# A change to a kernel

A Trainium2 kernel in raw Bass. Each change is traced through the code before it is run; then its result is given, and at the end why.

## The inputs

From the reference program:

~~~python
kernel_name = 'mk_adaln_d2_jaxref_r8_9ab8e8'
~~~

The reference program's inputs, by name, type and shape:

~~~text
L0_attn_x: float32 [2, 512, 512]
L0_attn_wq: float32 [512, 512]
L0_attn_wk: float32 [512, 128]
L0_attn_wv: float32 [512, 128]
L0_attn_wo: float32 [512, 512]
L0_ffn_A_w: float32 [512, 512]
L0_ffn_B_w: float32 [512, 512]
L0_ffn_Wq_w: float32 [16, 512]
L0_ffn_keys: float32 [64, 16]
L0_c: float32 [2, 512]
L0_wmod: float32 [512, 3072]
L1_attn_codes_attn: int32 [4, 512, 512]
L1_attn_scales_attn: float32 [4, 512, 8]
L1_attn_codes_gu: int32 [2, 1792, 512]
L1_attn_scales_gu: float32 [2, 1792, 8]
L1_attn_codes_down: int32 [512, 1792]
L1_attn_scales_down: float32 [512, 28]
L1_attn_lora_A_h: float32 [6, 16, 512]
L1_attn_lora_A_down: float32 [16, 1792]
L1_attn_lora_B_attn: float32 [4, 512, 16]
L1_attn_lora_B_gu: float32 [2, 1792, 16]
L1_attn_lora_B_down: float32 [512, 16]
L1_ffn_gate_q: int32 [1792, 512]
L1_ffn_gate_absmax: float32 [14336]
L1_ffn_up_q: int32 [1792, 512]
L1_ffn_up_absmax: float32 [14336]
L1_ffn_down_q: int32 [512, 1792]
L1_ffn_down_absmax: float32 [14336]
L1_c: float32 [2, 512]
L1_wmod: float32 [512, 3072]
~~~

## The kernel

This version passes the check below. Parts that the changes do not touch are left out, as marked.

~~~python
from contextlib import ExitStack
import numpy as np
import concourse.bass as bass
from concourse import mybir
F32 = mybir.dt.float32
F32R = mybir.dt.float32r
BF16 = mybir.dt.bfloat16
I32 = mybir.dt.int32
ALU = mybir.AluOpType
ACT = mybir.ActivationFunctionType
AX_X = mybir.AxisListType.X
P = 128
B, S, D = 2, 512, 512
T = B * S
NT = T // P
TB = S // P
KC = D // P
HEADS, GROUPS = 32, 8
HD = D // HEADS
REP = HEADS // GROUPS
KVW = GROUPS * HD
EXPERTS, RANK, TOPK = 64, 8, 16
ROUTER = 16
MLP = 1792
MC = MLP // P
LR = 16
EPS = 1e-5
MASKED = -1e30
COLS = [0, 1, 3, 4]
FIRST = [0, 1]
OTHER_ROWS = [(0, j) for j in range(2, 6)] + [(1, j) for j in range(6)]
RAMP = [
# ... lines 33 to 41 left out
PLANES = [7, 1, 2, 3, 4, 5, 6]
PW = 1024
LBW = 256
N_QKV, N_O = 6, 2
GU0, DN0 = 8, 22
GU1, DN1 = 29, 43
PIECES = 50
PIECES_AT = {2: (0, 1), 5: (2,), 7: (3,), 10: (4,), 12: (5,)}
STACKS = 3
RING = 3
AHEAD = 3
HEADS0_AT = [40, 44, 48, 52]
def ramp_at(n):
    if not 0 <= n < B * GROUPS * TB or n % 4 == 3:
        return None
    return divmod(n // 4 * 3 + n % 4, 8)
PROJECTIONS = [key for b in range(B) for key in [("q", b, h) for h in range(REP)] + [("vt", b), ("k", b), ("v", b)]]
def row_after(i):
    return OTHER_ROWS[i:i + 1]
def column_after(i):
    return [row for row in (row_after(i - 1) if i else []) if row[1] in COLS]
def job_list():
    jobs = []
    def mod(layer, js):
        for j in js:
            jobs.append((("modrow", layer, j), 0))
        for j in js:
            jobs.append((("modcol", layer, j), 0))
    def gates(name):
        for b in range(B):
            jobs.append(((name, b), 0))
    def norm(n):
        for b in range(B):
            for c in range(KC):
                jobs.append((("norm", n, b, c), 1))
# ... lines 77 to 125 left out
def build(nc, a, out):
    jobs = job_list()
    J = {key: n for n, (key, _) in enumerate(jobs)}
    CAST = {}
# ... lines 130 to 132 left out
    with ExitStack() as ctx:
        def sem(name):
            return ctx.enter_context(nc.semaphore(name))
# ... lines 136 to 138 left out
        def sb(name, shape, dt, where=None):
            size = int(np.prod(shape[1:])) * (2 if dt == BF16 else 4)
            if where is None:
                where = at[0]
                at[0] = (where + size + 31) // 32 * 32
            return nc.alloc_sbuf_tensor_at(name, shape, dt, offset=where)
        X = sb("X", [P, NT, D], F32)
        MR = sb("MR", [P, D], F32)
        gab0 = at[0]
        GAB = sb("GAB", [P, B, D], F32)
        MCOL = sb("MCOL", [P, 2, 4, KC, B], F32)
# ... lines 150 to 157 left out
        CT = sb("CT", [P, 2, KC, B], F32)
        ST6 = sb("ST6", [P, NT, 6], F32)
        MV = sb("MV", [P, NT, 2], F32)
        RS = sb("RS", [P, NT], F32)
        SD = sb("SD", [P, NT], F32)
        MX = sb("MX", [P, 2, REP], F32)
        MG = sb("MG", [P, 3, REP], F32)
        HH = sb("HH", [P, KC, T], F32R)
        HL = sb("HL", [P, KC, T], F32R)
        dec0 = at[0]
        CODE = sb("CODE", [P, 2, PW], I32)
        SCALE = sb("SCALE", [P, 2, PW], F32)
        PL = sb("PL", [P, 3, PW], F32)
        ACC = sb("ACC", [P, 2, PW], F32)
        wf0 = at[0]
        WF = sb("WF", [P, 2, PW + LBW], F32)
        R0 = at[0]
        K = 1024
        WM = sb("WM", [P, 3, KC, D], F32, dec0)
        WQKVF = sb("WQKVF", [P, KC, D + 2 * KVW], F32, dec0 + 24 * K)
        WQKVH = sb("WQKVH", [P, KC, D + 2 * KVW], F32R, R0 + 48 * K)
        WQKVL = sb("WQKVL", [P, KC, D + 2 * KVW], F32R, R0 + 60 * K)
        SCT = sb("SCT", [P, 2, KC, 32], F32, wf0)
        MRT = sb("MRT", [P, 2, D], F32, gab0)
        MRG = sb("MRG", [P, 4, D], F32, dec0 + 24 * K)
        GR = sb("GR", [P, D], F32, R0 + 72 * K)
        VT = sb("VT", [P, S], F32, R0 + 74 * K)
        FH = sb("FH", [P, KC, T], F32R, R0)
        FL = sb("FL", [P, KC, T], F32R, R0 + 16 * K)
        KH = sb("KH", [P, T], F32R, R0 + 32 * K)
        KL = sb("KL", [P, T], F32R, R0 + 36 * K)
        V = sb("V", [P, NT, GROUPS, 2, HD], F32, R0 + 40 * K)
        QS = sb("QS", [P, STACKS, REP, S], F32R, R0 + 76 * K)
        KS = sb("KS", [P, STACKS, S], F32R, dec0 + 40 * K)
        PT = sb("PT", [P, 2, TB, REP, P], F32, R0 + 48 * K)
        DG = sb("DG", [P, 2, REP, P], F32R, R0 + 64 * K)
        OT = sb("OT", [P, 2, S], F32, R0 + 68 * K)
        WT = [sb("WT0", [P, PW], F32, R0 + 72 * K), sb("WT1", [P, PW], F32, wf0)]
        NUM = sb("NUM", [P, KC, T], F32, dec0 - 32 * K)
        DEN = sb("DEN", [P, KC, T], F32, dec0 - 16 * K)
        WOF = sb("WOF", [P, KC, D], F32, dec0)
        ATF = sb("ATF", [P, KC, D], F32, dec0 + 8 * K)
        BTF = sb("BTF", [P, KC, D], F32, dec0 + 16 * K)
        WOH = sb("WOH", [P, KC, D], F32R, R0 + 48 * K)
        WOL = sb("WOL", [P, KC, D], F32R, R0 + 56 * K)
        ATH = sb("ATH", [P, KC, D], F32R, R0 + 64 * K)
        ATL = sb("ATL", [P, KC, D], F32R, R0 + 72 * K)
        BTH = sb("BTH", [P, KC, D], F32R, R0 + 80 * K)
        BTL = sb("BTL", [P, KC, D], F32R, R0 + 88 * K)
        RQF = sb("RQF", [P, KC, P], F32, wf0)
        RQH = sb("RQH", [P, KC, P], F32R, wf0 + 2 * K)
        RQL = sb("RQL", [P, KC, P], F32R, wf0 + 4 * K)
        KEYS = sb("KEYS", [ROUTER, EXPERTS], F32, wf0 + 6 * K)
        RQ = sb("RQ", [ROUTER, T], F32, R0)
        SCO = sb("SCO", [P, NT, EXPERTS], F32, R0 + 4 * K)
        SC1 = sb("SC1", [P, NT, EXPERTS], F32, R0 + 6 * K)
        SC2 = sb("SC2", [P, NT, EXPERTS], F32, R0 + 8 * K)
        EX = sb("EX", [P, NT, EXPERTS], F32, R0 + 10 * K)
        T8 = sb("T8", [P, NT, 2, 8], F32, R0 + 12 * K)
        NMX = sb("NMX", [P, NT], F32, R0 + 13 * K)
        SUM = sb("SUM", [P, NT], F32, R0 + 13 * K + 64)
        RSUM = sb("RSUM", [P, NT], F32, R0 + 13 * K + 128)
        GATE = sb("GATE", [P, NT, EXPERTS], F32, R0 + 96 * K)
        WSQ = sb("WSQ", [P, 2, PW], F32, R0 + 32 * K)
        WSO = sb("WSO", [P, 2, PW], F32, R0 + 56 * K)
        WQH = sb("WQH", [P, KC, D], F32R, R0 + 48 * K)
        WQL = sb("WQL", [P, KC, D], F32R, R0 + 56 * K)
        W2H = sb("W2H", [P, KC, D], F32R, R0 + 64 * K)
        W2L = sb("W2L", [P, KC, D], F32R, R0 + 72 * K)
        TL = sb("TL", [P, T], F32R, R0 + 86 * K)
        LF = sb("LF", [P, KC * P + D], F32, wf0)
        LQ = sb("LQ", [P, 2, KC * P + D], F32R, R0 + 32 * K)
        LOA = sb("LOA", [P, 2, KC * P], F32R, R0 + 80 * K)
        LOB = sb("LOB", [P, 2, D], F32R, R0 + 90 * K)
        LGA = sb("LGA", [P, 2, KC * P], F32R, R0 + 94 * K)
        X1T = sb("X1T", [P, S], F32, R0 + 44 * K)
        HID = sb("HID", [P, MC, T], F32, R0)
        WRH = sb("WRH", [P, RING, PW + LBW], F32R, R0 + 56 * K)
        WRL = sb("WRL", [P, RING, PW + LBW], F32R, R0 + 71 * K)
        SG = sb("SG", [P, 2, S], F32, R0 + 90 * K)
        TDH = sb("TDH", [P, T], F32R, R0 + 86 * K)
        TDL = sb("TDL", [P, T], F32R, R0 + 90 * K)
        LDBF = sb("LDBF", [P, D], F32, R0 + 96 * K)
        LDA = sb("LDA", [P, MC, 2 * LR], F32, R0 + 98 * K)
        LDBH = sb("LDBH", [P, D], F32R, R0 + 94 * K)
        LDBL = sb("LDBL", [P, D], F32R, R0 + 96 * K)
        assert R0 + 100 * K <= nc.sbuf_usable_end, (R0, nc.sbuf_usable_end)
        XN = [sb(f"XN{n}", [P, 4, D], F32, R0 + off * K) for n, off in enumerate((40, 40, 40, 0))]
        PS = ctx.enter_context(nc.psum_tensor("PS", [P, 8, 512], F32))
        def bank(key):
            return J[key] % 8
# ... lines 249 to 253 left out
        s_wqkv = sem("wqkv_loaded")
# ... lines 255 to 264 left out
        s_wqkvh = sem("wqkv_rounded")
        s_wqkvl = sem("wqkv_split")
# ... lines 267 to 288 left out
        s_ex = sem("router_exponentials_ready")
        s_code = [sem(f"codes_loaded_{i}") for i in range(2)]
        s_scale = [sem(f"scales_loaded_{i}") for i in range(2)]
        s_plane = sem("ramps_ready")
        s_used = sem("ramps_added")
        s_r0 = sem("first_ramps_ready")
        s_wf = sem("pieces_scaled")
        s_wh = sem("pieces_rounded")
        s_wl = sem("pieces_split")
        s_lora = [sem(f"lora_loaded_{i}") for i in range(3)]
        s_ldw = sem("lora_down_loaded")
        s_ph = sem("projection_weights_rounded")
        s_pl = sem("projection_weights_split")
        s_sg = sem("silu_ready")
        s_hsh = sem("hidden_rounded")
        s_hsl = sem("hidden_split")
# ... lines 305 to 314 left out
        class Chain:
            def __init__(self, eng, s):
                self.eng, self.s, self.n = eng, s, 0
            def __call__(self, ins):
                self.n += 1
                ins.then_inc(self.s, 1)
                self.eng.wait_ge(self.s, self.n)
        block = ctx.enter_context(nc.Block())
        GU_START = {0: GU0, 1: GU1}
        DN_START = {0: DN0, 1: DN1}
        HS_N = {0: 0, 1: MC}
        def slot(p):
            return (p - GU0) % RING
        def ring_no(p):
            return p - GU0 + 1
        def STC(n):
            return n * (TB * (TB + 1) // 2)
        def load_piece(sp, p):
            if p == 0:
                sp.wait_ge(s_mm, J["modrow", 1, 5] + 1)
            if p == N_QKV:
                sp.wait_ge(s_w0l, 1)
                sp.wait_ge(s_w0p, 3)
            if p >= 2:
                sp.wait_ge(s_plane, 7 * (p - 1))
                sp.wait_ge(s_r0, p - 1)
            sp.dma_start(CODE[:, p % 2], a["CODES"][p]).then_inc(s_code[p % 2], 16)
            if p >= 2:
                sp.wait_ge(s_wf, p - 1)
            for half in range(2):
                sp.dma_start(SCALE[64 * half:64 * half + 64, p % 2],
                             a["SCALES"][p, half:half + 1, :].to_broadcast([64, PW])).then_inc(s_scale[p % 2], 16)
# ... lines 347 to 352 left out
        def scale_loads(p):
            n = sum(2 + (GU0 <= q < DN0) for q in range(p % 2, p + 1, 2))
            return 16 * n
        def o_ramps(t):
            return [divmod(8 * N_QKV + 2 * t + i, 8) for i in range(2)]
        def projection_ramps(i):
            jobs_n = 2 * B * (KC + 1)
            first, last = (8 * AHEAD * x // jobs_n for x in (i, i + 1))
            return [divmod(8 * GU0 + step, 8) for step in range(first, last)]
# ... lines 362 to 377 left out
        def move_out(sp, n):
            b, g = divmod(n, GROUPS)
            sp.wait_ge(s_ot, n + 1)
            rows = slice(HD * g, HD * g + HD)
            cols = slice(b * S, b * S + S)
            for h in range(REP):
                sp.dma_start(NUM[rows, h, cols], OT[32 * h:32 * h + HD, n % 2]).then_inc(s_num[n % 2], 16)
                sp.dma_start(DEN[rows, h, cols], OT[32 * h + HD:32 * h + 32, n % 2]).then_inc(s_num[n % 2], 16)
        def copy_heads(act, n):
            act.wait_ge(s_pv, TB * (n + 1))
            if n >= 2:
                act.wait_ge(s_num[n % 2], 128 * (n // 2))
            nc.scalar.activation(OT[:, n % 2], PS[:, 7], ACT.Copy).then_inc(s_ot, 1)
        def weights_used(eng, p):
            for n in range(2):
                if GU_START[n] <= p < DN_START[n]:
                    eng.wait_ge(s_mm, J["gu", n, p - GU_START[n], B - 1, 1] + 1)
                elif DN_START[n] <= p < DN_START[n] + MC // 2:
                    hidden_used(eng, n, 2 * (p - DN_START[n]) + 1)
        def hidden_used(eng, n, k):
            if k < MC - 1:
                eng.wait_ge(s_hsu, (MC - 1) * n + k + 1)
            else:
                eng.wait_ge(s_mm, J["down", n, NT - 1] + 1)
        def tile_transposed(eng, u):
            g, ti = divmod(u, TB)
            if ti < TB - 1:
                eng.wait_ge(s_xnu, (TB - 1) * g + ti + 1)
            else:
                eng.wait_ge(s_mm, J["norm", g // B, g % B, KC - 1] + 1)
        def by_vector(n, k):
            return n == 1 and k % 2 == 1
        def hidden_is_split(eng, n, k):
            if by_vector(n, k):
                eng.wait_ge(s_hsv, k // 2 + 1)
            else:
                eng.wait_ge(s_hsl, MC * n + k + 1 if n == 0 else MC + k // 2 + 1)
        @block.sync
        def _(sp):
            sp.dma_start(CT[:], a["CT"]).then_inc(s_c, 16)
            for l in range(2):
                for j in range(6):
                    n = 6 * l + j
                    if n == len(FIRST):
                        sp.dma_start(WQKVF[:, :, 0:D], a["WQ"].rearrange("(c p) n -> p c n", p=P)).then_inc(s_wqkv, 16)
                    if n >= 3:
                        key = ("modrow", (n - 3) // 6, (n - 3) % 6)
                        sp.wait_ge(s_mm, J[key] + 1)
                    sp.dma_start(WM[:, n % 3], a[f"WM{l}"].rearrange("(c p) n -> p c n", p=P)[:, :, j * D:(j + 1) * D]
                                 ).then_inc(s_wm[n % 3], 16)
            for n in range(B * GROUPS + STACKS):
                if n >= STACKS:
                    move_out(sp, n - STACKS)
                if n < B * GROUPS:
                    load_stack(sp, n)
                for p in PIECES_AT.get(n, ()):
                    load_piece(sp, p)
                if n == B * GROUPS + STACKS - 2:
                    sp.wait_ge(s_wf, N_QKV)
                    sp.dma_start(WOF[:], a["WO"].rearrange("(c p) n -> p c n", p=P)).then_inc(s_wo, 16)
            for dst, name in ((ATF, "AT"), (BTF, "BT")):
                sp.dma_start(dst[:], a[name].rearrange("(c p) n -> p c n", p=P)).then_inc(s_l0w, 16)
            for p in range(N_QKV, PIECES):
                load_piece(sp, p)
            sp.wait_ge(s_out, 16 * NT)
        @block.gpsimd
        def _(pool):
# ... lines 445 to 453 left out
            def scale_piece(p):
                pool.wait_ge(s_used, 7 * (p + 1))
                pool.wait_ge(s_scale[p % 2], scale_loads(p))
                acc, sc = ACC[:, p % 2], SCALE[:, p % 2]
                if p < N_QKV:
                    dst = WT[p] if p < 2 else acc
                    if p < 2:
                        nc.gpsimd.tensor_tensor(dst[:], acc, sc, ALU.mult).then_inc(s_wf, 1)
                    else:
                        link(nc.gpsimd.tensor_tensor(acc, acc, sc, ALU.mult))
                elif p < GU0:
                    if p == N_QKV:
                        pool.wait_ge(s_mm, J["wo", NT - 1] + 1)
                    nc.gpsimd.tensor_tensor(WSO[:, p - N_QKV], acc, sc, ALU.mult).then_inc(s_wf, 1)
                else:
                    if p < GU0 + 2:
                        pool.wait_ge(s_pl, 5)
                    else:
                        pool.wait_ge(s_wl, ring_no(p) - 2)
                    nc.gpsimd.tensor_tensor(WF[:, p % 2, 0:PW], acc, sc, ALU.mult).then_inc(s_wf, 1)
            def add_piece(p):
                if p < 2:
                    return
                pool.wait_ge(s_wf, p)
                if p >= 4:
                    for i in range(STACKS):
                        pool.wait_ge(s_qks[i], 128 * len(range(i, B * GROUPS, STACKS)))
                dst = WT[p % 2][:] if p < 4 else WSQ[:, p % 2]
                nc.gpsimd.tensor_tensor(dst, WT[p % 2][:], ACC[:, p % 2], ALU.add).then_inc(s_wf, 1)
# ... lines 483 to 505 left out
            for i, (dst, raw, high) in enumerate(((RQL, RQF, RQH), (ATL, ATF, ATH), (BTL, BTF, BTH))):
                pool.wait_ge(s_w0h, i + 2)
                nc.gpsimd.tensor_tensor(dst[:], raw[:], high[:], ALU.subtract).then_inc(s_w0p, 1)
            for p in range(N_QKV, GU0):
                scale_piece(p)
            pool.wait_ge(s_ph, 1)
            nc.gpsimd.tensor_tensor(W2L[:].rearrange("p c n -> p (c n)"), WSO[:].rearrange("p a n -> p (a n)"),
                                    W2H[:].rearrange("p c n -> p (c n)"), ALU.subtract).then_inc(s_pl, 1)
            pool.wait_ge(s_ph, 2)
            pool.wait_ge(s_pl, 1)
            nc.gpsimd.tensor_tensor(WQL[:].rearrange("p c n -> p (c n)"), WSQ[:].rearrange("p a n -> p (a n)"),
                                    WQH[:].rearrange("p c n -> p (c n)"), ALU.subtract).then_inc(s_pl, 1)
            def split_piece(p):
                w = PW + (LBW if GU0 <= p < DN0 else 0)
                pool.wait_ge(s_wh, ring_no(p))
                nc.gpsimd.tensor_tensor(WRL[:, slot(p), 0:w], WF[:, p % 2, 0:w], WRH[:, slot(p), 0:w], ALU.subtract
                                        ).then_inc(s_wl, 1)
            def step(p):
                if p < PIECES:
                    scale_piece(p)
                if GU0 <= p - 1 < PIECES:
                    split_piece(p - 1)
            def hidden_split(n, k):
                i = HS_N[n] + k
                pool.wait_ge(s_hsh, i + 1)
                nc.gpsimd.tensor_tensor(HL[:, k % 4], HID[:, k], HH[:, k % 4], ALU.subtract).then_inc(s_hsl, 1)
            for p in range(GU0, GU0 + AHEAD):
                step(p)
            for n in range(2):
                for m in range(MC):
                    step(GU_START[n] + m + AHEAD)
                for k in range(2):
                    if not by_vector(n, k):
                        hidden_split(n, k)
                for i in range(MC // 2):
                    for k in (2 * i + 2, 2 * i + 3):
                        if k < MC and not by_vector(n, k):
                            hidden_split(n, k)
                    step(DN_START[n] + i + AHEAD)
        @block.scalar
        def _(act):
# ... lines 547 to 550 left out
            for dst, name in ((negid, "NEGID"), (identB, "IDENTB"), (maskB, "MASKB"), (sel, "SEL"), (sumsel, "SUMSEL")):
                act.dma_start(dst[:], a[name]).then_inc(s_const, 16)
            act.dma_start(WQKVF[:, :, D:D + KVW], a["WK"].rearrange("(c p) n -> p c n", p=P)).then_inc(s_wqkv, 16)
            act.dma_start(WQKVF[:, :, D + KVW:], a["WV"].rearrange("(c p) n -> p c n", p=P)).then_inc(s_wqkv, 16)
            act.wait_ge(s_c, 16)
            act.wait_ge(s_sct, 1)
            nc.scalar.activation(SCT[:, :, :, 0:B], CT[:], ACT.Silu).then_inc(s_silu, 1)
            act.wait_ge(s_ident, 16)
            nc.scalar.activation(identR[:], ident[:], ACT.Copy).then_inc(s_silu, 1)
            nc.scalar.activation(onesR[:], ident[:], ACT.Identity, scale=0.0, bias=1.0).then_inc(s_silu, 1)
            act.wait_ge(s_wqkv, 48)
            nc.scalar.activation(WQKVH[:], WQKVF[:], ACT.Copy).then_inc(s_wqkvh, 1)
            def deviations(n, b):
                act.wait_ge(s_var, 2 * n + b + 1)
                tiles = slice(b * TB, (b + 1) * TB)
                nc.scalar.activation(SD[:, tiles], MV[:, tiles, 1], ACT.Sqrt, bias=EPS).then_inc(s_sd, 1)
            def norm_round(n, b):
                layer, v = divmod(n, 2)
                for c in range(KC):
                    if (b, c) == (0, 0):
                        act.wait_ge(s_mc, n + 1)
                    act.wait_ge(s_mm, J["norm", n, b, c] + 1)
                    for dst, done in ((HH[:, c, b * S:(b + 1) * S], s_cast), (XN[n][:, 2 + c % 2], s_whole)):
                        if done is s_whole:
                            act.wait_ge(s_free, J["norm", n, b, c] - 1)
                        nc.scalar.activation(dst, PS[:, bank(("norm", n, b, c))], ACT.Identity,
                                             scale=MCOL[:, layer, 2 * v + 1, c, b:b + 1],
                                             bias=MCOL[:, layer, 2 * v, c, b:b + 1]).then_inc(done, 1)
            def norm(n):
                for b in range(B):
                    deviations(n, b)
                    norm_round(n, b)
            norm(0)
            for b in range(B):
                cols = slice(b * S, (b + 1) * S)
                for h in range(REP):
                    act.wait_ge(s_mm, J["q", b, h] + 1)
                    nc.scalar.activation(FH[:, h, cols], PS[:, bank(("q", b, h))], ACT.Copy).then_inc(s_cast, 1)
                act.wait_ge(s_mm, J["k", b] + 1)
                nc.scalar.activation(KH[:, cols], PS[:, bank(("k", b))], ACT.Copy).then_inc(s_cast, 1)
            def plane(p, i):
                n = 7 * p + i
                if i == 0:
                    act.wait_ge(s_code[p % 2], 16 * (p // 2 + 1))
                if n >= 3:
                    act.wait_ge(s_used, n - 2)
                r = PLANES[i]
                nc.scalar.activation(PL[:, n % 3], CODE[:, p % 2], ACT.Relu, scale=RAMP[r][0], bias=RAMP[r][1]
                                     ).then_inc(s_plane, 1)
            def planes(p):
                for i in range(7):
                    plane(p, i)
            def round_heads(b, h):
                act.wait_ge(s_div, b * REP + h + 1)
                nc.scalar.activation(FH[:, h, b * S:(b + 1) * S], NUM[:, h, b * S:(b + 1) * S], ACT.Copy
                                     ).then_inc(s_oh, 1)
# ... lines 607 to 639 left out
            nc.scalar.activation(ATH[:], ATF[:], ACT.Copy).then_inc(s_w0h, 1)
            nc.scalar.activation(BTH[:], BTF[:], ACT.Copy).then_inc(s_w0h, 1)
            norm(1)
            for t in range(NT):
                act.wait_ge(s_nmx, t + 1)
                nc.scalar.activation(EX[:, t], SCO[:, t], ACT.Exp, bias=NMX[:, t:t + 1]).then_inc(s_ex, 1)
            def round_piece(p):
                w = PW + (LBW if GU0 <= p < DN0 else 0)
                act.wait_ge(s_wf, p + 1)
                if GU0 <= p < DN0:
                    act.wait_ge(s_scale[p % 2], scale_loads(p))
                if p < GU0 + RING:
                    if p == GU0:
                        act.wait_ge(s_mm, J["o", B - 1, KC - 1] + 1)
                else:
                    weights_used(act, p - RING)
                nc.scalar.activation(WRH[:, slot(p), 0:w], WF[:, p % 2, 0:w], ACT.Copy).then_inc(s_wh, 1)
            for t in range(NT):
                act.wait_ge(s_mm, J["zt", t] + 1)
                nc.scalar.activation(FH[:, :, t * P:(t + 1) * P],
                                     PS[:, bank(("zt", t))].rearrange("p (c k) -> p c k", c=KC), ACT.Copy
                                     ).then_inc(s_cast, 1)
                for p, i in o_ramps(t):
                    if i > 0:
                        plane(p, i - 1)
            act.wait_ge(s_mm, J["z", NT - 1] + 1)
            act.wait_ge(s_wf, GU0)
            nc.scalar.activation(W2H[:].rearrange("p c n -> p (c n)"), WSO[:].rearrange("p a n -> p (a n)"),
                                 ACT.Copy).then_inc(s_ph, 1)
            nc.scalar.activation(WQH[:].rearrange("p c n -> p (c n)"), WSQ[:].rearrange("p a n -> p (a n)"),
                                 ACT.Copy).then_inc(s_ph, 1)
            act.dma_start(LF[:], a["LQKV"]).then_inc(s_lora[0], 16)
            norm(2)
            act.wait_ge(s_pl, 2)
            act.wait_ge(s_lora[0], 16)
            nc.scalar.activation(LQ[:, 0], LF[:], ACT.Copy).then_inc(s_ph, 1)
            act.wait_ge(s_pl, 3)
            act.dma_start(LF[:], a["LO"]).then_inc(s_lora[1], 16)
            act.wait_ge(s_lora[1], 16)
            nc.scalar.activation(LOA[:, 0], LF[:, 0:KC * P], ACT.Copy).then_inc(ch_act, 1)
            nc.scalar.activation(LOB[:, 0], LF[:, KC * P:], ACT.Copy).then_inc(s_ph, 1)
            act.wait_ge(s_pl, 4)
            act.dma_start(LF[:, 0:KC * P], a["LGA"]).then_inc(s_lora[2], 16)
            act.wait_ge(s_lora[2], 16)
            nc.scalar.activation(LGA[:, 0], LF[:, 0:KC * P], ACT.Copy).then_inc(s_ph, 1)
            def round_inner(key):
                act.wait_ge(s_mm, J[key] + 1)
                nc.scalar.activation(TL[:, key[1] * S:(key[1] + 1) * S], PS[:, bank(key)], ACT.Copy).then_inc(s_cast, 1)
            def ride(i):
                for p, step in projection_ramps(i):
                    if step > 0:
                        plane(p, step - 1)
# ... lines 692 to 708 left out
            def step(p):
                if GU0 + AHEAD <= p < PIECES:
                    planes(p)
                if GU0 <= p - 1 < PIECES:
                    round_piece(p - 1)
            def round_hidden(n, k):
                i = HS_N[n] + k
                if k < 4:
                    act.wait_ge(s_mm, J["gu", n, MC - 1, B - 1, 1] + 1)
                    if n == 0:
                        act.wait_ge(s_x1u, k + 1)
                else:
                    hidden_used(act, n, k - 4)
                act.wait_ge(s_free, J["gu", n, k, B - 1, 1] + 1)
                nc.scalar.activation(HH[:, k % 4], HID[:, k], ACT.Copy).then_inc(s_hsh, 1)
# ... lines 724 to 760 left out
        def _(dve):
            link = Chain(dve, ch_dve)
            def mod_row(l, j):
                dst = MRT[:, COLS.index(j) % 2] if j in COLS else MRG[:, 2 * l + j // 3]
                dve.wait_ge(s_mm, J["modrow", l, j] + 1)
                if j in COLS and (l, j) not in ((0, 0), (0, 1)):
                    before = 4 * l + COLS.index(j) - 2
                    dve.wait_ge(s_mm, J["modcol", before // 4, COLS[before % 4]] + 1)
                nc.vector.tensor_copy(dst, PS[:, bank(("modrow", l, j))]).then_inc(s_free, 1)
            def mod_column(l, j):
                v = COLS.index(j)
                dve.wait_ge(s_mm, J["modcol", l, j] + 1)
                nc.vector.reduce_sum(MCOL[:, l, v],
                                     PS[:, bank(("modcol", l, j))].rearrange("p (c k m) -> p c m k", k=KC, m=32)
                                     [:, :, 0:B, :], AX_X).then_inc(s_free, 1)
                if v % 2:
                    dve.wait_ge(s_free, J["modcol", l, j] + 1)
                    nc.vector.tensor_scalar(MCOL[:, l, v], MCOL[:, l, v], 1.0, None, ALU.add).then_inc(s_mc, 1)
            def gate_values():
                dve.wait_ge(s_free, J["gsum",] + 1)
                link(nc.vector.tensor_scalar(MR[:], GR[:], 0.0, 2.0, ALU.is_ge, ALU.mult))
                link(nc.vector.scalar_tensor_tensor(GR[:], GR[:], -1.0, GR[:], ALU.mult, ALU.max))
                link(nc.vector.tensor_scalar(GR[:], GR[:], 0.25, None, ALU.max))
                nc.vector.scalar_tensor_tensor(MR[:], MR[:], -1.0, GR[:], ALU.add, ALU.mult).then_inc(s_mr, 1)
            def stats(t):
                link(nc.vector.bn_stats(ST6[:, t], X[:, t]))
                ins = nc.vector.bn_aggr(MV[:, t], ST6[:, t])
                if t % TB == TB - 1:
                    ins.then_inc(s_var, 1)
                else:
                    link(ins)
            def normalise(n, b):
                dve.wait_ge(s_sd, B * n + b + 1)
                link(nc.vector.reciprocal(RS[:, b * TB:(b + 1) * TB], SD[:, b * TB:(b + 1) * TB]))
                for ti in range(TB):
                    t = b * TB + ti
                    u = (B * n + b) * TB + ti
                    if u % (B * TB) >= 2:
                        tile_transposed(dve, u - 2)
                    nc.vector.tensor_scalar(XN[n][:, u % 2], X[:, t], MV[:, t, 0:1], RS[:, t:t + 1],
                                            ALU.subtract, ALU.mult).then_inc(s_xn, 1)
            def modulate(n, b):
                for c in range(KC):
                    key = ("norm", n, b, c)
                    cols = slice(b * S, (b + 1) * S)
                    dve.wait_ge(s_cast, CAST[key])
                    dve.wait_ge(s_whole, (B * n + b) * KC + c + 1)
                    nc.vector.tensor_tensor(HL[:, c, cols], XN[n][:, 2 + c % 2], HH[:, c, cols], ALU.subtract
                                            ).then_inc(s_free, 1)
            def rest(dst, key, high, scale=None, rows=slice(0, P)):
                dve.wait_ge(s_mm, J[key] + 1)
                dve.wait_ge(s_cast, CAST[key])
                src = PS[rows, bank(key)]
                if scale is None:
                    ins = nc.vector.tensor_tensor(dst, src, high, ALU.subtract)
                else:
                    ins = nc.vector.scalar_tensor_tensor(dst, src, scale, high, ALU.mult, ALU.subtract)
                ins.then_inc(s_free, 1)
            def gates(name):
                for b in range(B):
                    dve.wait_ge(s_mm, J[name, b] + 1)
                    nc.vector.tensor_copy(GAB[:, b], PS[:, bank((name, b))]).then_inc(s_free, 1)
                dve.wait_ge(s_free, J[name, B - 1] + 1)
            def residual(key, t):
                dve.wait_ge(s_mm, J[key] + 1)
                link(nc.vector.tensor_tensor(PS[:, bank(key)], PS[:, bank(key)], GAB[:, t // TB], ALU.mult))
                nc.vector.tensor_tensor(X[:, t], X[:, t], PS[:, bank(key)], ALU.add).then_inc(s_free, 1)
                dve.wait_ge(s_free, J[key] + 1)
            def ramp(p, i):
                acc = ACC[:, p % 2]
                if i == 0:
                    dve.wait_ge(s_code[p % 2], 16 * (p // 2 + 1))
                    if p >= 2:
                        dve.wait_ge(s_wf, p - 1)
                    nc.vector.tensor_scalar(acc, CODE[:, p % 2], RAMP[0][0], RAMP[0][1], ALU.mult, ALU.add
                                            ).then_inc(s_r0, 1)
                    return
                n, r = 7 * p + i - 1, PLANES[i - 1]
                dve.wait_ge(s_plane, n + 1)
                if i == 1:
                    dve.wait_ge(s_r0, p + 1)
                    ins = nc.vector.scalar_tensor_tensor(acc, acc, RAMP[0][2], PL[:, n % 3], ALU.min, ALU.add)
                else:
                    dve.wait_ge(s_used, n)
                    ins = nc.vector.scalar_tensor_tensor(acc, PL[:, n % 3], RAMP[r][2], acc, ALU.min, ALU.add)
                ins.then_inc(s_used, 1)
            def hidden_split(n, k):
                dve.wait_ge(s_hsh, HS_N[n] + k + 1)
                nc.vector.tensor_tensor(HL[:, k % 4], HID[:, k], HH[:, k % 4], ALU.subtract).then_inc(s_hsv, 1)
            def decode(p):
                for i in range(8):
                    ramp(p, i)
            def divide(b, h):
                cols = slice(b * S, (b + 1) * S)
                for i in range(2):
                    dve.wait_ge(s_num[i], 512 * (b + 1))
                link(nc.vector.reciprocal(DEN[:, h, cols], DEN[:, h, cols]))
                nc.vector.tensor_tensor(NUM[:, h, cols], NUM[:, h, cols], DEN[:, h, cols], ALU.mult).then_inc(s_div, 1)
            def split_heads(b, h):
                cols = slice(b * S, (b + 1) * S)
                dve.wait_ge(s_oh, b * REP + h + 1)
                nc.vector.tensor_tensor(FL[:, h, cols], NUM[:, h, cols], FH[:, h, cols], ALU.subtract).then_inc(s_oL, 1)
            for b in range(B):
                dve.wait_ge(s_x[b], 16)
                for ti in range(TB):
                    stats(b * TB + ti)
                if b == 0:
                    for j in FIRST:
                        mod_row(0, j)
                    for j in FIRST:
                        mod_column(0, j)
                normalise(0, b)
                modulate(0, b)
                if b == 0:
                    dve.wait_ge(s_wqkvh, 1)
                    nc.vector.tensor_tensor(WQKVL[:], WQKVF[:], WQKVH[:], ALU.subtract).then_inc(s_wqkvl, 1)
            for i, key in enumerate(PROJECTIONS):
                b = key[1]
                cols = slice(b * S, (b + 1) * S)
                if key[0] == "q":
                    rest(FL[:, key[2], cols], key, FH[:, key[2], cols])
                elif key[0] == "k":
# ... lines 883 to 918 left out
            dve.wait_ge(s_w0h, 1)
            nc.vector.tensor_tensor(WOL[:], WOF[:], WOH[:], ALU.subtract).then_inc(s_w0l, 1)
            for h in range(REP):
                divide(1, h)
# ... lines 923 to 925 left out
            gates("ga0")
            for b in range(B):
                for ti in range(TB):
                    t = b * TB + ti
                    residual(("wo", t), t)
                    stats(t)
                if b:
                    modulate(1, b - 1)
                normalise(1, b)
            modulate(1, B - 1)
            for b in range(B):
                dve.wait_ge(s_mm, J["rq", b] + 1)
                nc.vector.tensor_copy(RQ[:, b * S:(b + 1) * S], PS[0:ROUTER, bank(("rq", b))]).then_inc(s_free, 1)
            for b in range(B):
                dve.wait_ge(s_mm, J["score", b] + 1)
                nc.vector.tensor_copy(SCO[:, b * TB:(b + 1) * TB].rearrange("p t e -> p (t e)"),
                                      PS[:, bank(("score", b)), 0:TB * EXPERTS]).then_inc(s_free, 1)
            dve.wait_ge(s_free, J["score", B - 1] + 1)
            for t in range(NT):
                link(nc.vector.max(T8[:, t, 0], SCO[:, t]))
                nc.vector.tensor_scalar(NMX[:, t:t + 1], T8[:, t, 0, 0:1], -1.0, None, ALU.mult).then_inc(s_nmx, 1)
                link(nc.vector.match_replace(SC1[:, t], T8[:, t, 0], SCO[:, t], -3e38))
                link(nc.vector.max(T8[:, t, 1], SC1[:, t]))
# ... lines 949 to 957 left out
            for i in range(NT + 2):
# ... lines 959 to 966 left out
                if 1 <= i <= NT:
# ... lines 968 to 971 left out
                    nc.vector.tensor_tensor(FL[:, :, cols], PS[:, bank(("zt", t))].rearrange("p (c k) -> p c k", c=KC),
                                            FH[:, :, cols], ALU.subtract).then_inc(s_free, 1)
                if i >= 2:
                    t = i - 2
                    residual(("y", t), t)
                    stats(t)
                if 1 <= i <= NT:
                    for p, step in o_ramps(i - 1):
                        ramp(p, step)
            for b in range(B):
                normalise(2, b)
                modulate(2, b)
            dve.wait_ge(s_ph, 3)
            nc.vector.tensor_tensor(LQ[:, 1], LF[:], LQ[:, 0], ALU.subtract).then_inc(s_pl, 1)
            dve.wait_ge(s_ph, 4)
            dve.wait_ge(ch_act, 1)
            link(nc.vector.tensor_tensor(LOA[:, 1], LF[:, 0:KC * P], LOA[:, 0], ALU.subtract))
            nc.vector.tensor_tensor(LOB[:, 1], LF[:, KC * P:], LOB[:, 0], ALU.subtract).then_inc(s_pl, 1)
            dve.wait_ge(s_ph, 5)
            nc.vector.tensor_tensor(LGA[:, 1], LF[:, 0:KC * P], LGA[:, 0], ALU.subtract).then_inc(s_pl, 1)
            def inner(key):
                cols = slice(key[1] * S, (key[1] + 1) * S)
                rest(TL[64:P, cols], key, TL[64:P, cols], rows=slice(64, P))
            def ride(i):
                for p, step in projection_ramps(i):
                    ramp(p, step)
# ... lines 998 to 1004 left out
            for b in range(B):
                inner(("to", b))
                ride((B + b) * (KC + 1))
                for m in range(KC):
                    key, cols = ("o", b, m), slice(b * S, (b + 1) * S)
                    dve.wait_ge(s_mm, J[key] + 1)
                    link(nc.vector.tensor_tensor(X1T[:], PS[:, bank(key)], HH[:, m, cols], ALU.add))
                    nc.vector.tensor_tensor(X1T[:], X1T[:], HL[:, m, cols], ALU.add).then_inc(s_x1, 1)
                    dve.wait_ge(s_cast, CAST[key])
                    nc.vector.tensor_tensor(HL[:, m, cols], X1T[:], HH[:, m, cols], ALU.subtract).then_inc(s_free, 1)
                    dve.wait_ge(s_free, J[key] + 1)
                    ride((B + b) * (KC + 1) + m + 1)
            for b in range(B):
                inner(("tgu", b))
            for n in range(2):
                for m in range(MC):
                    decode(GU_START[n] + m + AHEAD)
                    for b in range(B):
# ... lines 1023 to 1025 left out
                        nc.vector.tensor_tensor(HID[:, m, b * S:(b + 1) * S], SG[:, i % 2],
                                                PS[:, bank(("gu", n, m, b, 1))], ALU.mult).then_inc(s_free, 2)
                if n == 0:
                    dve.wait_ge(s_ldh, 1)
                    nc.vector.tensor_tensor(LDBL[:], LDBF[:], LDBH[:], ALU.subtract).then_inc(s_ldl, 1)
                    for b in range(B):
                        cols = slice(b * S, (b + 1) * S)
                        rest(TDL[:, cols], ("td", b), TDH[:, cols])
                gates(f"g{n}")
                if n == 1:
                    hidden_split(n, 1)
                for i in range(MC // 2):
                    if DN_START[n] + i + AHEAD < PIECES:
                        decode(DN_START[n] + i + AHEAD)
                    if n == 1 and 2 * i + 3 < MC:
                        hidden_split(n, 2 * i + 3)
                for b in range(B):
                    for ti in range(TB):
                        t = b * TB + ti
                        residual(("down", n, t), t)
                        if n == 0:
                            stats(t)
                    if n == 0:
                        if b:
                            modulate(3, b - 1)
                        normalise(3, b)
                if n == 0:
                    modulate(3, B - 1)
        @block.tensor
        def _(pe):
            def begin(key):
                if J[key] >= 8:
                    pe.wait_ge(s_free, J[key] - 7)
                return PS[:, bank(key)]
            def product(dst, left, right, start=True, stop=True):
                pairs = [(left(k), right(k)) for k in range(KC)]
                for k, ((lh, ll), (rh, rl)) in enumerate(pairs):
                    nc.tensor.matmul(dst, lh, rh, start=start and k == 0, stop=False)
                    nc.tensor.matmul(dst, ll, rh, start=False, stop=False)
                    ins = nc.tensor.matmul(dst, lh, rl, start=False, stop=stop and k == KC - 1)
                return ins
            def h_cols(cols):
                return lambda k: (HH[:, k, cols], HL[:, k, cols])
            def f_cols(cols):
                return lambda k: (FH[:, k, cols], FL[:, k, cols])
            def pair(hi, lo, cols):
                return lambda k: (hi[:, k, cols], lo[:, k, cols])
            def mod_row(l, j):
                n = 6 * l + j
                if n == 0:
                    pe.wait_ge(s_silu, 1)
                dst = begin(("modrow", l, j))
                pe.wait_ge(s_wm[n % 3], 16 * (n // 3 + 1))
                for k in range(KC):
                    q = 32 * k
                    ins = nc.tensor.matmul(dst[q:q + 32], SCT[:, l, k], WM[:, n % 3, k], start=True, stop=True,
                                           tile_position=(0, q))
                ins.then_inc(s_mm, 1)
            def mod_column(l, j):
                dst = begin(("modcol", l, j))
                pe.wait_ge(s_free, J["modrow", l, j] + 1)
                for c in range(KC):
                    ins = nc.tensor.transpose(dst[:, c * P:(c + 1) * P],
                                              MRT[:, COLS.index(j) % 2, c * P:(c + 1) * P], ident[:])
                ins.then_inc(s_mm, 1)
            def norm(n):
                for b in range(B):
                    dst = [begin(("norm", n, b, c)) for c in range(KC)]
                    for ti in range(TB):
                        u = (B * n + b) * TB + ti
                        pe.wait_ge(s_xn, u + 1)
                        for c in range(KC):
                            ins = nc.tensor.transpose(dst[c][:, ti * P:(ti + 1) * P],
                                                      XN[n][:, u % 2, c * P:(c + 1) * P], ident[:])
                            if ti == TB - 1:
                                ins.then_inc(s_mm, 1)
                        if ti < TB - 1:
                            ins.then_inc(s_xnu, 1)
            def gates(name, l, w):
                pe.wait_ge(s_mr, 1)
                for b in range(B):
                    dst = begin((name, b))
                    q = 64 * l + 32 * w
                    nc.tensor.matmul(dst, sel[q:q + B, b], MR[q:q + B], start=True, stop=True).then_inc(s_mm, 1)
# ... lines 1110 to 1239 left out
            def inner(key, weights):
                cols = slice(key[1] * S, (key[1] + 1) * S)
                product(begin(key), lambda k: tuple(weights[:, i, k * P:(k + 1) * P] for i in range(2)),
                        (f_cols if key[0] == "to" else h_cols)(cols)).then_inc(s_mm, 1)
            def outer(dst, weights, b):
                nc.tensor.matmul(dst, weights[0], TL[:, b * S:(b + 1) * S], start=False, stop=False)
                return nc.tensor.matmul(dst, weights[1], TL[:, b * S:(b + 1) * S], start=False, stop=True)
# ... lines 1247 to 1277 left out
                            def w(k):
                                off = (mat * KC + k) * P
                                return WRH[:, slot(p), off:off + P], WRL[:, slot(p), off:off + P]
# ... lines 1281 to 1336 left out
    def f(name):
        return np.asarray(x[name])
    def pad_cols(m, copies, width):
        out = np.zeros((m.shape[0], P), m.dtype)
        for off in copies:
            out[:, off:off + m.shape[1]] = m
        return out.reshape(-1, P, P).transpose(1, 0, 2)
    def pad_rows(m, copies):
        out = np.zeros((P, m.shape[1]), m.dtype)
        for off in copies:
            out[off:off + m.shape[0]] = m
        return out
# ... lines 1349 to 1358 left out
    def attn(codes):
        return codes.reshape(D, 2, 2, P).transpose(1, 3, 2, 0).reshape(2, P, PW)
    def attn_s(s):
        return s.reshape(D, 2, 2, 2).transpose(1, 3, 2, 0).reshape(2, 2, PW)
    def gu(g, u):
        return np.stack([g, u]).reshape(2, MC, P, KC, P).transpose(1, 4, 0, 3, 2).reshape(MC, P, PW)
    def gu_s(g, u):
        return np.stack([g, u]).reshape(2, MC, P, KC, 2).transpose(1, 4, 0, 3, 2).reshape(MC, 2, PW)
    def down(w):
        return w.reshape(D, MC // 2, 2, P).transpose(1, 3, 2, 0).reshape(MC // 2, P, PW)
    def down_s(s):
        return s.reshape(D, MC // 2, 2, 2).transpose(1, 3, 2, 0).reshape(MC // 2, 2, PW)
# ... lines 1371 to 1411 left out
def kernel(**inputs):
    import concourse.bacc as bacc
    from concourse.bass_utils import run_bass_kernel_spmd
    nc = bacc.Bacc("TRN2", target_bir_lowering=False, num_devices=1)
    arrays = layout(inputs)
    a = {k: nc.dram_tensor(f"in_{k}", v.shape, mybir.dt.from_np(v.dtype), kind="ExternalInput").ap()
         for k, v in arrays.items()}
    out = nc.dram_tensor("out_x", (T, D), F32, kind="ExternalOutput").ap()
    build(nc, a, out)
    r = run_bass_kernel_spmd(nc, [{f"in_{k}": v for k, v in arrays.items()}], core_ids=[0])
    return r.results[0]["out_x"].reshape(B, S, D)
~~~

## The check

Each version is built for the chip and then run in the instruction-level simulator with its race detector on. The run must end, and the outputs must be finite and agree with the reference within bounds. A version can fail by a data race, a semaphore race, a deadlock, NaN or inf, wrong values, a read of memory that it has not written, or a refusal by the build. The simulator fills memory that was never written with NaN and refuses most reads of bytes that still belong to an earlier tile. The race detector takes semaphore waits and drains, with what follows from them, as order. Queue order serves between TensorE's matmuls and transposes, except in the row-tile case below; on another engine it does not order a compute instruction's write after an earlier compute instruction's read, whatever the distance. It also counts as data races, when nothing orders them, two engines on one PSUM bank and 32-partition quadrant, reads included; two matmuls from different row tiles of one tiling mode into one bank and quadrant; and two Pool instructions in which different Q7 cores both read or both write the same 16 partitions, the cores being counted from each operand's start partition. A wait on an engine's compute instruction covers its earlier compute instructions. Most reads of SBUF or PSUM bytes last written under another tensor's name are refused, padding included.

## Change 1, to the kernel above

~~~diff
--- before.py
+++ after.py
@@ -292,6 +292,7 @@
         s_plane = sem("ramps_ready")
         s_used = sem("ramps_added")
         s_r0 = sem("first_ramps_ready")
+        s_r0g = sem("first_ramps_ready_by_gpsimd")
         s_wf = sem("pieces_scaled")
         s_wh = sem("pieces_rounded")
         s_wl = sem("pieces_split")
@@ -337,7 +338,7 @@
                 sp.wait_ge(s_w0p, 3)
             if p >= 2:
                 sp.wait_ge(s_plane, 7 * (p - 1))
-                sp.wait_ge(s_r0, p - 1)
+                wait_first_ramp(sp, p - 2)
             sp.dma_start(CODE[:, p % 2], a["CODES"][p]).then_inc(s_code[p % 2], 16)
             if p >= 2:
                 sp.wait_ge(s_wf, p - 1)
@@ -405,8 +406,13 @@
                 eng.wait_ge(s_xnu, (TB - 1) * g + ti + 1)
             else:
                 eng.wait_ge(s_mm, J["norm", g // B, g % B, KC - 1] + 1)
+        def ramp_by_gpsimd(p):
+            return GU1 + AHEAD <= p < DN1 + AHEAD
+        def wait_first_ramp(eng, p):
+            same = [q for q in range(p + 1) if ramp_by_gpsimd(q) == ramp_by_gpsimd(p)]
+            eng.wait_ge(s_r0g if ramp_by_gpsimd(p) else s_r0, len(same))
         def by_vector(n, k):
-            return n == 1 and k % 2 == 1
+            return n == 1 and k % 2 == 0
         def hidden_is_split(eng, n, k):
             if by_vector(n, k):
                 eng.wait_ge(s_hsv, k // 2 + 1)
@@ -520,7 +526,15 @@
                 pool.wait_ge(s_wh, ring_no(p))
                 nc.gpsimd.tensor_tensor(WRL[:, slot(p), 0:w], WF[:, p % 2, 0:w], WRH[:, slot(p), 0:w], ALU.subtract
                                         ).then_inc(s_wl, 1)
+            def first_ramp(p):
+                if p >= 2:
+                    pool.wait_ge(s_wf, p - 1)
+                pool.wait_ge(s_code[p % 2], 16 * (p // 2 + 1))
+                nc.gpsimd.tensor_scalar(ACC[:, p % 2], CODE[:, p % 2], RAMP[0][0], RAMP[0][1], ALU.mult, ALU.add
+                                        ).then_inc(s_r0g, 1)
             def step(p):
+                if ramp_by_gpsimd(p + 1):
+                    first_ramp(p + 1)
                 if p < PIECES:
                     scale_piece(p)
                 if GU0 <= p - 1 < PIECES:
@@ -532,11 +546,13 @@
             for p in range(GU0, GU0 + AHEAD):
                 step(p)
             for n in range(2):
-                for m in range(MC):
+                for m in range(MC - 1):
                     step(GU_START[n] + m + AHEAD)
                 for k in range(2):
                     if not by_vector(n, k):
                         hidden_split(n, k)
+                    if k == 0:
+                        step(DN_START[n] - 1 + AHEAD)
                 for i in range(MC // 2):
                     for k in (2 * i + 2, 2 * i + 3):
                         if k < MC and not by_vector(n, k):
@@ -558,8 +574,6 @@
             act.wait_ge(s_ident, 16)
             nc.scalar.activation(identR[:], ident[:], ACT.Copy).then_inc(s_silu, 1)
             nc.scalar.activation(onesR[:], ident[:], ACT.Identity, scale=0.0, bias=1.0).then_inc(s_silu, 1)
-            act.wait_ge(s_wqkv, 48)
-            nc.scalar.activation(WQKVH[:], WQKVF[:], ACT.Copy).then_inc(s_wqkvh, 1)
             def deviations(n, b):
                 act.wait_ge(s_var, 2 * n + b + 1)
                 tiles = slice(b * TB, (b + 1) * TB)
@@ -579,8 +593,14 @@
             def norm(n):
                 for b in range(B):
                     deviations(n, b)
+                for b in range(B):
                     norm_round(n, b)
-            norm(0)
+            for b in range(B):
+                deviations(0, b)
+            norm_round(0, 0)
+            act.wait_ge(s_wqkv, 48)
+            nc.scalar.activation(WQKVH[:], WQKVF[:], ACT.Copy).then_inc(s_wqkvh, 1)
+            norm_round(0, 1)
             for b in range(B):
                 cols = slice(b * S, (b + 1) * S)
                 for h in range(REP):
@@ -662,6 +682,9 @@
                 for p, i in o_ramps(t):
                     if i > 0:
                         plane(p, i - 1)
+                if t == NT - 2:
+                    deviations(2, 0)
+            deviations(2, 1)
             act.wait_ge(s_mm, J["z", NT - 1] + 1)
             act.wait_ge(s_wf, GU0)
             nc.scalar.activation(W2H[:].rearrange("p c n -> p (c n)"), WSO[:].rearrange("p a n -> p (a n)"),
@@ -669,7 +692,8 @@
             nc.scalar.activation(WQH[:].rearrange("p c n -> p (c n)"), WSQ[:].rearrange("p a n -> p (a n)"),
                                  ACT.Copy).then_inc(s_ph, 1)
             act.dma_start(LF[:], a["LQKV"]).then_inc(s_lora[0], 16)
-            norm(2)
+            for b in range(B):
+                norm_round(2, b)
             act.wait_ge(s_pl, 2)
             act.wait_ge(s_lora[0], 16)
             nc.scalar.activation(LQ[:, 0], LF[:], ACT.Copy).then_inc(s_ph, 1)
@@ -829,6 +853,8 @@
             def ramp(p, i):
                 acc = ACC[:, p % 2]
                 if i == 0:
+                    if ramp_by_gpsimd(p):
+                        return
                     dve.wait_ge(s_code[p % 2], 16 * (p // 2 + 1))
                     if p >= 2:
                         dve.wait_ge(s_wf, p - 1)
@@ -838,7 +864,7 @@
                 n, r = 7 * p + i - 1, PLANES[i - 1]
                 dve.wait_ge(s_plane, n + 1)
                 if i == 1:
-                    dve.wait_ge(s_r0, p + 1)
+                    wait_first_ramp(dve, p)
                     ins = nc.vector.scalar_tensor_tensor(acc, acc, RAMP[0][2], PL[:, n % 3], ALU.min, ALU.add)
                 else:
                     dve.wait_ge(s_used, n)
@@ -870,10 +896,10 @@
                     for j in FIRST:
                         mod_column(0, j)
                 normalise(0, b)
-                modulate(0, b)
-                if b == 0:
-                    dve.wait_ge(s_wqkvh, 1)
-                    nc.vector.tensor_tensor(WQKVL[:], WQKVF[:], WQKVH[:], ALU.subtract).then_inc(s_wqkvl, 1)
+            modulate(0, 0)
+            dve.wait_ge(s_wqkvh, 1)
+            nc.vector.tensor_tensor(WQKVL[:], WQKVF[:], WQKVH[:], ALU.subtract).then_inc(s_wqkvl, 1)
+            modulate(0, 1)
             for i, key in enumerate(PROJECTIONS):
                 b = key[1]
                 cols = slice(b * S, (b + 1) * S)
@@ -929,10 +955,9 @@
                     t = b * TB + ti
                     residual(("wo", t), t)
                     stats(t)
-                if b:
-                    modulate(1, b - 1)
                 normalise(1, b)
-            modulate(1, B - 1)
+            for b in range(B):
+                modulate(1, b)
             for b in range(B):
                 dve.wait_ge(s_mm, J["rq", b] + 1)
                 nc.vector.tensor_copy(RQ[:, b * S:(b + 1) * S], PS[0:ROUTER, bank(("rq", b))]).then_inc(s_free, 1)
@@ -980,6 +1005,7 @@
                         ramp(p, step)
             for b in range(B):
                 normalise(2, b)
+            for b in range(B):
                 modulate(2, b)
             dve.wait_ge(s_ph, 3)
             nc.vector.tensor_tensor(LQ[:, 1], LF[:], LQ[:, 0], ALU.subtract).then_inc(s_pl, 1)
@@ -1033,12 +1059,12 @@
                         rest(TDL[:, cols], ("td", b), TDH[:, cols])
                 gates(f"g{n}")
                 if n == 1:
-                    hidden_split(n, 1)
+                    hidden_split(n, 0)
                 for i in range(MC // 2):
                     if DN_START[n] + i + AHEAD < PIECES:
                         decode(DN_START[n] + i + AHEAD)
-                    if n == 1 and 2 * i + 3 < MC:
-                        hidden_split(n, 2 * i + 3)
+                    if n == 1 and 2 * i + 2 < MC:
+                        hidden_split(n, 2 * i + 2)
                 for b in range(B):
                     for ti in range(TB):
                         t = b * TB + ti
@@ -1046,11 +1072,10 @@
                         if n == 0:
                             stats(t)
                     if n == 0:
-                        if b:
-                            modulate(3, b - 1)
                         normalise(3, b)
                 if n == 0:
-                    modulate(3, B - 1)
+                    for b in range(B):
+                        modulate(3, b)
         @block.tensor
         def _(pe):
             def begin(key):
~~~

### Trace

1. The hunks in order.
 - New semaphore `s_r0g`.
 - `load_piece` waits for the first ramp of piece p-2 through `wait_first_ramp`, which picks `s_r0g` or `s_r0`.
 - `ramp_by_gpsimd` holds for GU1+3=32 <= p < DN1+3=46; `by_vector` flips from odd to even k for n=1.
 - Pool gains `first_ramp(p)` (writes ACC, reads CODE), called from `step(p-1)`. `step(24)` and `step(45)` move between hidden splits 0 and 1.
 - ScalarE: the WQKVH copy moves between the two `norm_round(0, b)`; both `deviations` precede both roundings; `deviations(2, *)` move into and after the zt loop.
 - VectorE: `ramp` skips i=0 for 32..45; both `normalise` precede both `modulate` in all four norms; WQKVL lies between the modulates; hidden splits take even k.

2. Counts of the first ramps. VectorE makes pieces 0..31 and 46..49, Pool makes 32..45. `load_piece(34)` asks `s_r0g` >= 1 (piece 32). `load_piece(47)` asks for piece 45, `s_r0g` >= 14. `load_piece(48)` asks for piece 46, `s_r0` >= 33, and piece 46 is VectorE's 33rd increment. The counts match. The helper is defined below `load_piece` in the source, but is called only inside the engine blocks, after its definition.

3. Are all 14 Pool first ramps issued? Pool steps run 8..10, 11..23, 24, 25..31, then 32..44, 45, 46..52. `step(31)` issues ramp 32, `step(32)` issues 33, and `step(44)` issues 45. `step(45)` sees 46 and issues none. No step is lost or doubled by `range(MC - 1)`: the removed trip is `step(DN_START[n] - 1 + AHEAD)`, 24 and 45.

4. Is ACC free when Pool writes it? For p=33, `pool.wait_ge(s_wf, 32)` means piece 31 is scaled, so its read of ACC[1] is complete. That scaling waited `s_used` >= 224, which covers VectorE's accesses to the slot. VectorE's ramp 1 of piece 33 waits `s_r0g` >= 2 before touching `acc`. Piece 46 returns to VectorE, which waits `s_wf` >= 45: piece 44 is scaled, and Pool's first ramp of 44 came before it. Both directions close.

5. CODE. Pool waits `s_code[p % 2]` >= 16*(p//2+1), and the next DMA into the slot waits for seven planes of p and for Pool's ramp. No later DMA can fill the count early. The instruction has one int32 SBUF input, an fp32 SBUF output and immediates, touches no PSUM, and starts at partition 0 like its Pool neighbours, so the cores keep their own partitions. The arithmetic is the same multiply and add.

6. Can Pool block on CODE? `step(p)` first waits for CODE(p+1). The sync queue issues that after planes(p-1), first ramp p-1 and `s_wf` >= p-1 for SCALE(p). First ramp p-1 came in Pool `step(p-2)`, or in VectorE's decode(p-1) where p-1 is below 32, planes(p-1) needs VectorE's decode(p-1), and neither needs Pool `step(p)`. At the layer boundary, `step(32)` waits for CODE 33, which needs planes(31) from the end of the first down phase, before norm 3. For p >= 32 there is no LBW load (`GU0 <= p < DN0`). No cycle.

7. Pool `hidden_split(0, 0)` now precedes `step(24)`. It waits for `round_hidden(0, 0)`, hence for gu m=13, piece 21, split in `step(22)`. ScalarE before that runs planes(24) and round_piece(23). The latter needs `s_wf` >= 24, given by `step(23)`, and `weights_used` of piece 20. VectorE decode(24) needs `s_wf` >= 23. None needs scale 24 or split 23. ScalarE's printed `step(25)` would need scale 24. Whether it stands before `round_hidden(0, 0)` is in left-out lines; no printed line shows it there, so no cycle is established.

8. Hidden splits of n=1. VectorE issues k=0, then 2..12, giving `s_hsv` 1..7 against `k // 2 + 1`. Pool issues 1, 3, ..., 13, giving `s_hsl` MC+1..MC+7 against `MC + k // 2 + 1`. Each k is split once. HL[k % 4] is free because `round_hidden` waits for k-4 to be used, or for gu when k < 4. For deadlock: ScalarE rounds 6 and 7 wait for 2 and 3 to be used. VectorE splits 2 after decode(46), which needs planes(46) only, and Pool splits 3 before `step(46)`. Rounds 8 and 9 wait for 4 and 5: VectorE's split 4 follows decode(47), and Pool's split 5 precedes `step(47)`. The last trip, k=12, has no decode before it. The pipeline advances.

9. Norm order: can `normalise(n, 1)` run before `modulate(n, 0)`? Its last tiles wait for transposes of b=1, and `begin(("norm", n, 1, 3))` asks `s_free` >= J[norm,n,0,0]: eight norm jobs fill eight banks, and only earlier jobs must be free. Those are the wo jobs, the z, zt and y jobs, or the down jobs, all freed before on VectorE; in norm 0 they are jobs 0..3. `s_sd` for b=1 comes from `deviations(n, 1)`, now before any rounding. Rounding c=2 waits for modulate c=0, which then becomes reachable. The s_free order stays the job order.

10. XN slots 2 and 3 hold the ScalarE results, while `normalise` uses `u % 2`, so early normalising does not touch them. Rounding b=1, c=0 waits `s_free` >= J-1, which is modulate of b=0, c=2, the last reader of slot 2. RS and MV of the two batches are disjoint slices. Before the next norm rewrites them, the modulates wait on `s_cast`, which follows s_xn through TensorE and ScalarE.

11. Norms 1 and 3: ScalarE waits for `s_var` of b=1 before rounding b=0. VectorE's `normalise(1, 0)` needs only `s_sd` 3 and transposes whose `begin` needs wo 0..3 free. Residuals 4..7 need only TensorE. Norm 3 has the same shape with down.

12. Norm 2: `deviations(2, 0)` at t=6 waits `s_var` >= 5, from VectorE at i=5, which uses casts and planes up to t=4, already issued. `deviations(2, 1)` waits for stats(7) at i=9. The casts and planes of t=7 are issued before it. W2H and WQH, now later, write over 48..72 K and are not operands of residual y in any printed line. SD counts stay 5 and 6.

13. The WQKV move: HH rounding of b=0 precedes the WQKVH copy, and `modulate(0, 0)` precedes VectorE's wait `s_wqkvh` >= 1. ScalarE reaches the copy once rounding c=3 has seen modulate c=1, which is earlier on VectorE. WQKVF is loaded by DMAs issued before any dependent wait. XN0 ends at R0+48K, where WQKVH starts. The s_cast order is untouched. MRG overlaps WQKVF, but rows 2 and 5 are written only in or after the projections, behind WQKVL.

14. Weighing: every printed wait closes on slots, counts and progress. The riskiest new access is Pool's write of ACC in `first_ramp`, closed by `pool.wait_ge(s_wf, p - 1)` before and `wait_first_ramp(dve, p)` after. The residual risk is the ScalarE order around the hidden roundings, in left-out lines. The forecast is that the version passes.

Verdict before the run: it passes the check (chance of passing: 83 in 100).

### Result

The version passed the check.

## Why change 1 passed

A near version failed with a semaphore race:

~~~text
SemaphoreRace: Pool (I-1661) increments semaphore 153:first_ramps_ready from 32 to 33 and is not ordered after DVE (I-5685)'s wait for it >= 32, which can be met by DVE (I-5682) (incremented it to 32) and also by this update: on hardware the wait may pass after either.
~~~

From that version to this one:

~~~diff
--- before.py
+++ after.py
@@ -293,4 +293,5 @@
         s_used = sem("ramps_added")
         s_r0 = sem("first_ramps_ready")
+        s_r0g = sem("first_ramps_ready_by_gpsimd")
         s_wf = sem("pieces_scaled")
         s_wh = sem("pieces_rounded")
@@ -338,5 +339,5 @@
             if p >= 2:
                 sp.wait_ge(s_plane, 7 * (p - 1))
-                sp.wait_ge(s_r0, p - 1)
+                wait_first_ramp(sp, p - 2)
             sp.dma_start(CODE[:, p % 2], a["CODES"][p]).then_inc(s_code[p % 2], 16)
             if p >= 2:
@@ -408,4 +409,7 @@
         def ramp_by_gpsimd(p):
             return GU1 + AHEAD <= p < DN1 + AHEAD
+        def wait_first_ramp(eng, p):
+            same = [q for q in range(p + 1) if ramp_by_gpsimd(q) == ramp_by_gpsimd(p)]
+            eng.wait_ge(s_r0g if ramp_by_gpsimd(p) else s_r0, len(same))
         def by_vector(n, k):
             return n == 1 and k % 2 == 0
@@ -528,5 +532,5 @@
                 pool.wait_ge(s_code[p % 2], 16 * (p // 2 + 1))
                 nc.gpsimd.tensor_scalar(ACC[:, p % 2], CODE[:, p % 2], RAMP[0][0], RAMP[0][1], ALU.mult, ALU.add
-                                        ).then_inc(s_r0, 1)
+                                        ).then_inc(s_r0g, 1)
             def step(p):
                 if ramp_by_gpsimd(p + 1):
@@ -861,5 +865,5 @@
                 dve.wait_ge(s_plane, n + 1)
                 if i == 1:
-                    dve.wait_ge(s_r0, p + 1)
+                    wait_first_ramp(dve, p)
                     ins = nc.vector.scalar_tensor_tensor(acc, acc, RAMP[0][2], PL[:, n % 3], ALU.min, ALU.add)
                 else:
~~~

The weak point is the hand-over of the first ramp from VectorE to Pool at piece 32. The waits inside Pool's `first_ramp(32)` are for `s_wf` >= 31 and for CODE 32. The CODE 32 load waited for 217 planes and for the first ramp of piece 30. None of these follows VectorE's wait for its own first ramp of piece 31, and the message reports that Pool's earlier instructions do not supply that order either.

In the near version Pool and VectorE both incremented `s_r0`, and that wait was `dve.wait_ge(s_r0, p + 1)`, which is 32 for p=31. The message matches: DVE I-5682 brings the semaphore to 32, I-5685 waits for 32, and Pool I-1661 raises it from 32 to 33 unordered. If Pool's update came first, the wait could pass before VectorE's ramp had completed. The deciding rule is in the message, and the check lists a semaphore race as a failure: an increment that is not ordered after a wait must not be able to meet it in place of the increment that the wait counts on.

Here Pool uses `.then_inc(s_r0g, 1)`, so each semaphore has one incrementing engine. `wait_first_ramp` counts only pieces of the same engine: piece 31 asks `s_r0` >= 32, piece 32 asks `s_r0g` >= 1, and piece 46 asks `s_r0` >= 33. ACC is protected separately by `pool.wait_ge(s_wf, p - 1)`.

On a chip. No chip run of this version is shown, and a pass in the simulator leaves that open.

The trace in hindsight. The forecast was right. Step 2 decided it by counting 32 first ramps before Pool's 14 and the 33rd at piece 46. It tested only that the counts are reached, not whether a shared semaphore would be ambiguous, so it closed the real risk only in part.

Step 12 is false in "W2H and WQH, now later, write over 48..72 K": they write 48..56 K and 64..72 K, each 8 KiB, and 56..64 K is WSO, the source of W2H.

Step 8 is false in "which needs planes(46) only": `decode(46)` also waits for CODE 46 and for `s_wf` >= 45, which Pool's `step(44)` gives before its hidden splits of n=1, so the conclusion stands.

Step 7 left the ScalarE order around the hidden roundings open on left-out lines; the pass settles it for the simulator. Steps 9 and 11 lean on job order in the partly left-out `job_list`, as with "jobs 0..3".

To carry over. When some increments of a counting semaphore move to another engine, check whether any wait can be met by either engine's increment. If nothing orders the new increment after that wait or after the increments that the wait counts, look for a separate semaphore per engine and recount every threshold, including where the work returns to the first engine.
